# A change to a kernel

A Trainium2 kernel in raw Bass. Each change is traced through the code before it is run; then its result is given, and at the end why.

## The inputs

From the reference program:

~~~python
kernel_name = 'mk_seq_postln_d1_jaxref_r4_7e9052'
~~~

The reference program's inputs, by name, type and shape:

~~~text
L0_attn_x: float32 [8, 1024, 256]
L0_attn_Wq: float32 [256, 256]
L0_attn_bq: float32 [256]
L0_attn_Wk: float32 [256, 256]
L0_attn_bk: float32 [256]
L0_attn_Wv: float32 [256, 256]
L0_attn_bv: float32 [256]
L0_attn_Wo: float32 [256, 256]
L0_attn_bo: float32 [256]
L0_attn_gamma: float32 [256]
L0_attn_beta: float32 [256]
L0_ffn_w_gate: float32 [704, 256]
L0_ffn_w_up: float32 [704, 256]
L0_ffn_w_down: float32 [256, 704]
~~~

## The kernel

This version passes the check below. Parts that the changes do not touch are left out, as marked.

~~~python
from contextlib import ExitStack
import concourse.bass as bass
from concourse import mybir
F32 = mybir.dt.float32
F32R = mybir.dt.float32r
F16 = mybir.dt.float16
BF16 = mybir.dt.bfloat16
U16 = mybir.dt.uint16
U32 = mybir.dt.uint32
I32 = mybir.dt.int32
ALU = mybir.AluOpType
ACT = mybir.ActivationFunctionType
AX = mybir.AxisListType
P = 128
BLK = 16
HD = 16
EPS_K = 1e-6
EPS_LN = 1e-5
SCALE_MIN = 1e-12
NUDGE = 1.0 + 2.0 ** -21
F16_ONE = 2.0 ** -14
ROUND_HALF = 0x100
ROUND_MASK = 0xFE00
def after(eng, sem, count):
    if not (isinstance(count, int) and count <= 0):
        eng.wait_ge(sem, count)
def build(nc, x, Wq, bq, Wk, bk, Wv, bv, Wo, bo, gamma, beta, w_gate, w_up, w_down, out):
    B, S, D = x.shape
    I = w_gate.shape[0]
    KT = D // P
    TPB = S // P
    T = B * TPB
    HALF = TPB // 2
    LAG = 4
    STEPS = 6
    NP = TPB // 2
    IH = I // 2
    VW = D + I
    VB, VC = VW // BLK, 8
    DB, IB = D // BLK, I // BLK
    XC = D // P
    HC = VC - XC
# ... lines 43 to 45 left out
    with ExitStack() as ctx:
        def sb(name, shape, dt=F32):
            return ctx.enter_context(nc.sbuf_tensor(name, shape, dt))
        def sem(name):
            return ctx.enter_context(nc.semaphore(name))
# ... lines 51 to 67 left out
        ARENA = 16960
        arena = sb("arena", [P, ARENA])
        at = [0]
        def take(words):
            at[0] += words
            assert at[0] <= ARENA, at[0]
            return arena[:, at[0] - words:at[0]]
# ... lines 75 to 91 left out
        z1 = take(2 * D).rearrange("p (j d) -> p j d", j=2)
        w1 = take(2 * 2 * D).rearrange("p (s j d) -> p s j d", s=2, j=2)
        xbeta = take(TPB * D).rearrange("p (j d) -> p j d", d=D)
        st1, st2 = (take(12).rearrange("p (j n) -> p j n", j=2) for _ in range(2))
        mv1 = take(4).rearrange("p (j n) -> p j n", j=2)
        mv2 = take(8).rearrange("p (s j n) -> p s j n", s=2, j=2)
        ve1, rstd1, nmr1 = (take(2) for _ in range(3))
        ve2, rstd2, nmr2 = (take(4).rearrange("p (s j) -> p s j", s=2) for _ in range(3))
        at[0] = 0
        am, sn, s14, inv = (take(2 * VB).rearrange("p (s n) -> p s n", s=2) for _ in range(4))
# ... lines 102 to 113 left out
        NW = 2 * I * D // P + D * I // P
# ... lines 115 to 122 left out
        wam, wsn, ws14, winv = wsmall
        rows_st = w1.rearrange("p s j d -> p (s j d)")[0:2, 0:3 * D + P]
        def halves(y):
            return y.bitcast(BF16).rearrange("p (n two) -> p n two", two=2)[:, :, 1]
        def blocks(a):
            return a.rearrange("p (g e) -> p g e", e=BLK)
        def each(a):
            return a.unsqueeze(2).broadcast_to([P, a.shape[1], BLK])
        xT_hi, xT_lo = (a[:, :].rearrange("p (k n) -> p k n", k=KT) for a in (actT_hi, actT_lo))
        vT_hi, vT_lo = (a[:, :].rearrange("p (s c n) -> p s c n", s=2, c=VC) for a in (actT_hi, actT_lo))
        def f32(a):
            return a.bitcast(F32)
        ps = [ctx.enter_context(nc.psum_tensor(f"bank{i}", [P, 512], F32)) for i in range(8)]
# ... lines 136 to 149 left out
        x_plus = sem("x_plus")
        o_ps, y1_s, st1_s, mv1_s, ve1_s, rstd1_s, nmr1_s, z1_s, zg_s, w1_s = (
            sem(n) for n in ("o_ps", "y1_done", "st1_done", "mv1_done", "ve1_done", "rstd1_done", "nmr1_done", "z1_done",
                             "zg_done", "w1_done"))
        st2_s, mv2_s, ve2_s, rstd2_s, nmr2_s, x1_s = (
            sem(n) for n in ("st2_done", "mv2_done", "ve2_done", "rstd2_done", "nmr2_done", "x1_done"))
        phase_a = sem("phase_a")
# ... lines 157 to 164 left out
        GU_TILES = 2 * I // P
        DW = KT * I
        CH = [(0, DW), (DW, DW + 6 * D), (DW + 6 * D, NW)]
        WG = []
# ... lines 169 to 176 left out
        W_BANKS = (2, 3, 6, 7)
        def wg_view(g):
            _, cols, hi, _ = WG[g]
            v = ps[W_BANKS[g % 4]][:, 0:len(cols) * P]
            return v if len(hi.shape) == 2 else v.rearrange("p (k n) -> p k n", n=P)
        def there(t):
            return not isinstance(t, int) or 0 <= t < T
        def joint(n):
            return there(n) or there(n - LAG)
        def columns(n):
            return 0 if there(n) else D, VW if there(n - LAG) else D
        def chunks(n):
            return 0 if there(n) else XC, VC if there(n - LAG) else XC
        def bank_chunks(n):
            c0, c1 = chunks(n)
            return [(ps[4 + a // 4][:, a % 4 * P:(a % 4 + b - a) * P].rearrange("p (k n) -> p k n", n=P), a, b)
                    for a, b in ((c0, min(c1, 4)), (4, c1)) if a < b]
# ... lines 194 to 226 left out
        def _(pe):
            def split_product(dst, stat, mov, n, begun=False):
                for k in range(n):
                    (sh, sl), (mh, ml) = stat(k), mov(k)
                    nc.tensor.matmul(dst, sl, mh, start=(k == 0 and not begun), stop=False)
                    nc.tensor.matmul(dst, sh, ml, start=False, stop=False)
                    last = nc.tensor.matmul(dst, sh, mh, start=False, stop=(k == n - 1))
                return last
            def x_transpose(t0, r):
                for j in (2 * r, 2 * r + 1):
                    if j % 2 == 0:
                        pe.wait_ge(x_in[r], t0 * 2 + 16)
                    after(pe, xT_lo_s, t0 + (j - 1))
                    for k in range(KT):
                        last = nc.tensor.transpose(ps[j % 2][:, k * P:(k + 1) * P], xin[:, j, k * P:(k + 1) * P],
                                                   ident[:, :])
                    last.then_inc(xT_ps, 1)
            def kv_project(t0, r):
                for j in (2 * r, 2 * r + 1):
                    pe.wait_ge(xT_lo_s, t0 + (j + 1))
                    after(pe, k_act, t0 + 2 * r)
                    after(pe, v_s, t0 + 2 * r)
                    c = slice(j * P, (j + 1) * P)
                    nc.tensor.matmul(ps[2 + j % 2][:, :], rows[:, 3 * D:], rows[:, 0:2 * D], start=True, stop=False)
                    split_product(ps[2 + j % 2][:, :], lambda k: (xT_hi[:, k, c], xT_lo[:, k, c]),
                                  lambda k: (wkv_hi[:, k, :], wkv_lo[:, k, :]), KT, begun=True).then_inc(kv_ps, 1)
            def kv_accumulate(t0, r):
                pe.wait_ge(k_hat, t0 + (2 * r + 2))
                if r == 0:
                    after(pe, kvt_s, t0)
                for jj in range(2):
                    j = 2 * r + jj
                    for m in range(KT):
                        last = nc.tensor.matmul(ps[4 + m][:, 0:P], vb[:, r % 3, jj, m * P:(m + 1) * P],
                                                khat[:, r % 2, jj, m * P:(m + 1) * P],
                                                start=(j == 0), stop=(j == TPB - 1))
                    last.then_inc(kv_acc, 1)
            def q_project(t0, g):
                for m in range(KT):
                    u = KT * g + m
                    if u < 2:
                        after(pe, y1_s, t0 + (u - 1))
                    else:
                        pe.wait_ge(q_act, t0 + (2 * (u - 1)))
                    c = slice(g * 512, (g + 1) * 512)
                    split_product(ps[6 + u % 2][:, :],
                                  lambda k: (wq_hi[:, k, m * P:(m + 1) * P], wq_lo[:, k, m * P:(m + 1) * P]),
                                  lambda k: (xT_hi[:, k, c], xT_lo[:, k, c]), KT).then_inc(q_ps, 2)
            def kv_out(t0):
                for m in range(KT):
                    pe.wait_ge(kvt_s, t0 + (4 * (m + 1)))
                    pe.wait_ge(q_act, t0 + (6 + 2 * m))
                    nc.tensor.matmul(ps[6 + m][:, 0:D], kvt[:, m, :], wo_sb[:, m, :],
                                     start=True, stop=True).then_inc(mo_ps, 4)
            def attend(t0, r):
                for j in (2 * r, 2 * r + 1):
# ... lines 283 to 292 left out
                    last.then_inc(o_ps, 1)
            def batch(t0, new=True, old=True, more=True):
                for s in range(STEPS):
                    if new and s < NP:
                        kv_project(t0, s)
                    if new and s < 2:
                        x_transpose(t0, s + 2)
                    if old and s < NP:
                        attend(t0 - TPB, s)
                    if new and s >= NP:
                        q_project(t0, s - NP)
                    if new and s >= 2:
                        kv_accumulate(t0, s - 2)
                if more:
                    x_transpose(t0 + TPB, 0)
                if new:
                    kv_out(t0)
                if more:
                    x_transpose(t0 + TPB, 1)
# ... lines 312 to 315 left out
            pe.wait_ge(rows_s, 2)
            batch(0, old=False)
            pe.wait_ge(k_act, TPB)
            pe.wait_ge(v_s, TPB)
# ... lines 320 to 333 left out
            def gate_up(t, s, half):
                after(pe, h_s, 2 * t + (half - 1))
                for w in range(2):
                    c = slice(w * I + half * IH, w * I + (half + 1) * IH)
                    last = split_product(ps[2 * half + w][:, 0:IH], lambda k: (vT_hi[:, s, k, :], vT_lo[:, s, k, :]),
                                         lambda k: (wgu_hi[:, k, c], wgu_lo[:, k, c]), KT)
                last.then_inc(gu_ps, 1)
            def turn(n, s):
                c0, c1 = chunks(n)
                pe.wait_ge(deq_s, n + 1)
                after(pe, vT_lo_s, n)
                for c in range(c0, c1):
                    last = nc.tensor.transpose(ps[4 + c // 4][:, (c % 4) * P:(c % 4 + 1) * P],
                                               va[:, s, c * P:(c + 1) * P], ident[:, :])
                last.then_inc(vT_ps, 1)
            def down(t, s):
                after(pe, r3_s, t - 1)
                rows = [min(P, I - k * P) for k in range(HC)]
                js = s
                split_product(ps[6 + s][:, 0:D],
                              lambda k: (vT_hi[0:rows[k], js, XC + k, :], vT_lo[0:rows[k], js, XC + k, :]),
                              lambda k: (wd_hi[0:rows[k], k, :], wd_lo[0:rows[k], k, :]), HC).then_inc(dn_ps, 1)
            def step(t, n):
                if joint(t):
                    pe.wait_ge(vT_lo_s, t + 1)
                if there(t):
                    gate_up(t, n % 2, 0)
                if joint(t + 1):
                    turn(t + 1, (n + 1) % 2)
                if there(t):
                    gate_up(t, n % 2, 1)
                if there(t - LAG):
                    down(t - LAG, n % 2)
# ... lines 367 to 376 left out
        def _(act):
            for i, row in enumerate((bk, bv, bo)):
                act.dma_start(rows_st[:, i * D:(i + 1) * D], row.partition_broadcast(2)).then_inc(rows_in, 16)
            act.dma_start(beta_b[:, :], beta.partition_broadcast(P)).then_inc(rows_in, 16)
            act.dma_start(bq_c[:, :], bq.rearrange("(m p) -> p m", p=P), allow_slow_non_contiguous=True).then_inc(consts_in, 16)
            act.dma_start(wo_sb[:, :, :], Wo.rearrange("(k p) n -> p k n", p=P)).then_inc(consts_in, 16)
            act.dma_start(gamma_b[:, :], gamma.partition_broadcast(P)).then_inc(consts_in, 16)
            nc.scalar.preload_act_table_set("natural_log_exp_and_others")
            def first_highs():
                x_high(0, 0)
                act.wait_ge(rows_st_s, 1)
                nc.scalar.activation(rows_hi[:, :], rows_st, ACT.Copy).then_inc(rows_hi_s, 1)
                x_high(0, 1)
                act.wait_ge(watt_in, 48)
                nc.scalar.activation(wkv_hi[:, :, :], wkv_st, ACT.Copy).then_inc(watt_hi, 1)
                nc.scalar.activation(wq_hi[:, :, :], wq_st, ACT.Copy).then_inc(watt_hi, 1)
                act.wait_ge(consts_in, 3 * 16)
            def w_f16_chunk(c):
                a, b = CH[c]
                act.wait_ge(w_scaled, c + 1)
                nc.scalar.activation(wqn[:, a:b], halves(wy[:, a:b]), ACT.Copy, scale=F16_ONE).then_inc(w_f16, 1)
            def x_high(t0, r):
                for j in (2 * r, 2 * r + 1):
                    act.wait_ge(xT_ps, t0 + (j + 1))
                    nc.scalar.activation(xT_hi[:, :, j * P:(j + 1) * P],
                                         ps[j % 2][:, 0:D].rearrange("p (k n) -> p k n", k=KT),
                                         ACT.Copy).then_inc(xT_hi_s, 1)
            def k_maps(t0, r, jj):
                act.wait_ge(kv_ps, t0 + (2 * r + jj + 1))
                nc.scalar.activation(kexp[:, jj, :], ps[2 + jj][:, 0:D], ACT.Exp)
                nc.scalar.activation(krelu[:, jj, :], ps[2 + jj][:, 0:D], ACT.Relu).then_inc(k_act, 1)
            def k_squares(t0, r):
                act.wait_ge(k_feat, t0 + (2 * r + 2))
                nc.scalar.activation(ksq, kf[:, r % 2, :], ACT.Square).then_inc(k_sq, 2)
            def k_seeds(t0, r):
                act.wait_ge(k_ssq, t0 + (2 * r + 2))
                nc.scalar.activation(klog, ssq, ACT.Ln, bias=eps_k[:, :]).then_inc(k_log, 2)
                act.wait_ge(k_log, t0 + (2 * r + 2))
                nc.scalar.activation(kseed, klog, ACT.Exp, scale=-0.5).then_inc(k_seed, 2)
            def q_maps(t0, u):
                act.wait_ge(q_ps, t0 + (2 * (u + 1)))
                after(act, q_feat, t0 + (2 * (u - 1)))
                b = bq_c[:, u % KT:u % KT + 1]
                nc.scalar.activation(qexp[:, u % 2, :], ps[6 + u % 2][:, :], ACT.Exp, bias=b)
                nc.scalar.activation(qrelu[:, u % 2, :], ps[6 + u % 2][:, :], ACT.Relu, bias=b).then_inc(q_act, 2)
            def ln1_apply(t0, r):
                act.wait_ge(nmr1_s, t0 + (2 * r + 2))
                for jj in range(2):
                    last = nc.scalar.activation(z1[:, jj, :], y1[:, r % 2, jj, :], ACT.Identity,
                                                scale=rstd1[:, jj:jj + 1], bias=nmr1[:, jj:jj + 1])
                last.then_inc(z1_s, 2)
            def ln2_apply(t0, r):
                act.wait_ge(nmr2_s, t0 + (2 * r + 2))
                for jj in range(2):
                    nc.scalar.activation(resid[:, bass.ds(t0 + (2 * r + jj), 1), :, :].rearrange("p t g e -> p (t g e)"),
                                         w1[:, r % 2, jj, :], ACT.Identity, scale=rstd2[:, r % 2, jj:jj + 1],
                                         bias=nmr2[:, r % 2, jj:jj + 1]).then_inc(x1_s, 1)
            def batch(t0, new=True, old=True, more=True, weights=False):
                u0 = t0 - TPB
                for s in range(STEPS):
                    if new and s < NP:
                        k_maps(t0, s, 0)
                    if new and s < NP:
                        k_maps(t0, s, 1)
                    if new and 0 <= s - 1 < NP:
                        k_seeds(t0, s - 1)
                    if new and s < 2:
                        x_high(t0, s + 2)
                    if new and s >= NP:
                        q_maps(t0, 2 * (s - NP))
                        q_maps(t0, 2 * (s - NP) + 1)
                    if more and s == STEPS - 1:
                        x_high(t0 + TPB, 0)
                    if old and 3 <= s < STEPS - 1:
                        ln2_apply(u0, s - 3)
                    if old and 0 < s < NP:
                        ln1_apply(u0, s - 1)
                    if old and s == STEPS - 1:
                        ln1_apply(u0, NP - 1)
                    if new and s < NP:
                        k_squares(t0, s)
                    if not new:
                        begin(s)
                    if weights and 0 <= s - 2 < len(CH):
                        w_f16_chunk(s - 2)
                if new:
                    for m in range(KT):
                        act.wait_ge(mo_ps, t0 + (4 * (m + 1)))
                        nc.scalar.activation(mo[:, m, :], ps[6 + m][:, 0:D], ACT.Copy).then_inc(mo_sb, 4)
                if more:
                    x_high(t0 + TPB, 1)
                if old:
                    ln2_apply(u0, 2)
                    ln2_apply(u0, 3)
            first_highs()
            batch(0, old=False, weights=True)
            for g, (_, _, hi, _) in enumerate(WG):
                act.wait_ge(wT_ps, g + 1)
                nc.scalar.activation(hi, wg_view(g), ACT.Copy).then_inc(wT_hi, 1)
            with act.Fori(1, B - 1) as b:
                batch(b * TPB)
            batch(T - TPB, more=False)
            nc.scalar.drain().then_inc(phase_a, 1)
            nc.scalar.preload_act_table_set("silu_and_others")
            def to_f16(n, s):
                a, b = columns(n)
                act.wait_ge(scaled, n + 1)
                after(act, deq_s, n - 1)
                nc.scalar.activation(vq[:, s, :].bitcast(F16)[:, a:b], halves(vy[:, s, a:b]), ACT.Copy,
                                     scale=F16_ONE).then_inc(f16_s, 1)
            def high(n, s):
                act.wait_ge(vT_ps, n + 1)
                if there(n - 2):
                    after(act, gu_ps, 2 * n - 2)
                after(act, dn_ps, n - LAG - 1)
                parts = bank_chunks(n)
                for view, a, b in parts:
                    nc.scalar.activation(vT_hi[:, s, a:b, :], view, ACT.Copy).then_inc(vT_hi_s, 3 - len(parts))
            def silu(t, half):
                act.wait_ge(gu_ps, 2 * t + (half + 1))
                after(act, h_s, 2 * t + (half - 1))
                nc.scalar.activation(gact[:, half, :], ps[2 * half][:, 0:IH], ACT.Silu).then_inc(g_act, 1)
            def ln3_apply(t, n):
                s = n % 2
                act.wait_ge(nmr3_s, t + 1)
                if s == 0:
                    after(act, stored[n // 2], (t - n) * 4)
                nc.scalar.activation(ob[:, n // 2, s, :], r3[:, s, :], ACT.Identity, scale=rstd3[:, s:s + 1],
                                     bias=nmr3[:, s:s + 1]).then_inc(ob_s, 1)
            def step(t, n):
                if there(t):
                    silu(t, 0)
                if joint(t + 1):
                    high(t + 1, (n + 1) % 2)
                if there(t):
                    silu(t, 1)
                if joint(t + 3):
                    to_f16(t + 3, (n + 1) % 2)
                if there(t - 6):
                    ln3_apply(t - 6, (n + 2) % 4)
            def begin(s):
                if s == 1:
                    act.wait_ge(phase_a, 4)
                    to_f16(0, 0)
                elif s == 2:
                    to_f16(1, 1)
                elif s == 3:
                    high(0, 0)
                    to_f16(2, 0)
            batch(T, new=False, more=False)
            for t in range(12):
                step(t, t % 4)
# ... lines 529 to 534 left out
        def _(dve):
# ... lines 536 to 539 left out
            def first_lows():
                dve.wait_ge(rows_in, 4 * 16)
                dve.wait_ge(small_set, 4)
                nc.vector.tensor_tensor(rows_st[:, 2 * D:3 * D], rows_st[:, 2 * D:3 * D], beta_b[0:2, :],
                                        ALU.subtract).then_inc(rows_st_s, 1)
                x_low(0, 0)
                dve.wait_ge(rows_hi_s, 1)
                nc.vector.tensor_tensor(rows[:, 0:3 * D], rows_st[:, 0:3 * D], f32(rows_hi[:, 0:3 * D]),
                                        ALU.subtract).then_inc(rows_lo_s, 1)
                nc.vector.tensor_copy(rows[:, 3 * D:], f32(rows_hi[:, 3 * D:])).then_inc(rows_s, 1)
                dve.wait_ge(rows_lo_s, 1)
                nc.vector.tensor_copy(rows[0:1, 0:3 * D], f32(rows_hi[0:1, 0:3 * D])).then_inc(rows_s, 1)
                x_low(0, 1)
                for i, (lo, hi, st) in enumerate(((wkv_lo, wkv_hi, wkv_st), (wq_lo, wq_hi, wq_st))):
                    dve.wait_ge(watt_hi, i + 1)
                    nc.vector.tensor_tensor(lo[:, :, :], st, f32(hi[:, :, :]), ALU.subtract).then_inc(watt_lo, 1)
            def scales_of(a, sn_, s14_, inv_, sem_sn, sem_sc, v):
                nc.vector.tensor_scalar(sn_, a, NUDGE / 6.0, SCALE_MIN * NUDGE, ALU.mult, ALU.max).then_inc(sem_sn, 1)
                nc.vector.tensor_scalar(s14_, a, 1.0 / 6.0 / F16_ONE, SCALE_MIN / F16_ONE, ALU.mult, ALU.max)
                dve.wait_ge(sem_sn, v)
                nc.vector.reciprocal(inv_, sn_).then_inc(sem_sc, 1)
            def half_up(q, sem_half, sem_round, v):
                nc.vector.tensor_scalar(q, q, ROUND_HALF, None, ALU.add).then_inc(sem_half, 1)
                dve.wait_ge(sem_half, v)
                nc.vector.tensor_scalar(q, q, ROUND_MASK, None, ALU.bitwise_and).then_inc(sem_round, 1)
            def w_scales(c):
                g = slice(CH[c][0] // BLK, CH[c][1] // BLK)
                dve.wait_ge(wffn_in, 5 * 16)
                nc.vector.tensor_reduce(wam[:, g], blocks(wraw[:, CH[c][0]:CH[c][1]]), AX.X, ALU.max,
                                        apply_absolute_value=True).then_inc(w_amax, 1)
                dve.wait_ge(w_amax, c + 1)
                scales_of(wam[:, g], wsn[:, g], ws14[:, g], winv[:, g], w_nudged, w_scale_s, c + 1)
            def w_round(c):
                dve.wait_ge(w_f16, c + 1)
                half_up(wqn[:, CH[c][0]:CH[c][1]].bitcast(U16), w_half, w_rounded, c + 1)
            def x_low(t0, r):
                for j in (2 * r, 2 * r + 1):
                    c = slice(j * P, (j + 1) * P)
                    dve.wait_ge(xT_hi_s, t0 + (j + 1))
                    nc.vector.tensor_tensor(xT_lo[:, :, c], ps[j % 2][:, 0:D].rearrange("p (k n) -> p k n", k=KT),
                                            f32(xT_hi[:, :, c]), ALU.subtract).then_inc(xT_lo_s, 1)
            def v_copy(t0, r, jj):
                if r == 3:
                    dve.wait_ge(kv_acc, t0 + 2)
                dve.wait_ge(k_act, t0 + (2 * r + jj + 1))
                nc.vector.tensor_copy(vb[:, r % 3, jj, :], ps[2 + jj][:, D:2 * D]).then_inc(v_s, 1)
            def k_features(t0, r):
                dve.wait_ge(k_act, t0 + (2 * r + 2))
                after(dve, k_hat, t0 + (2 * r - 2))
                nc.vector.scalar_tensor_tensor(out=kf[:, r % 2, :], in0=kexp.rearrange("p j c -> p (j c)"), scalar=1.0,
                                               in1=krelu.rearrange("p j c -> p (j c)"), op0=ALU.min,
                                               op1=ALU.add).then_inc(k_feat, 2)
            def k_sums(t0, r):
                dve.wait_ge(k_sq, t0 + (2 * r + 2))
                after(dve, k_norm, t0 + 2 * r)
                nc.vector.tensor_reduce(ssq, ksq.rearrange("p (g e) -> p g e", e=HD), AX.X, ALU.add).then_inc(k_ssq, 2)
            def k_newton(t0, r, part):
                v = t0 + (2 * r + 2)
                if part == 0:
                    dve.wait_ge(k_seed, v)
                    nc.vector.scalar_tensor_tensor(out=ku, in0=ssq, scalar=EPS_K, in1=kseed, op0=ALU.add,
                                                   op1=ALU.mult).then_inc(k_u, 2)
                elif part == 1:
                    dve.wait_ge(k_u, v)
                    nc.vector.scalar_tensor_tensor(out=kv_, in0=ku, scalar=-0.5, in1=kseed, op0=ALU.mult,
                                                   op1=ALU.mult).then_inc(k_v, 2)
                else:
                    dve.wait_ge(k_v, v)
                    nc.vector.scalar_tensor_tensor(out=knorm[:, r % 2, :], in0=kv_, scalar=1.5, in1=kseed, op0=ALU.add,
                                                   op1=ALU.mult).then_inc(k_norm, 2)
            def q_features(t0, u):
                dve.wait_ge(q_act, t0 + (2 * (u + 1)))
                nc.vector.scalar_tensor_tensor(out=qfT[:, u % KT, (u // KT) * 512:(u // KT + 1) * 512],
                                               in0=qexp[:, u % 2, :], scalar=1.0, in1=qrelu[:, u % 2, :],
                                               op0=ALU.min, op1=ALU.add).then_inc(q_feat, 2)
            def ln1_sum(t0, r):
                for jj in range(2):
                    j = 2 * r + jj
                    dve.wait_ge(o_ps, t0 + (j + 1))
                    if jj == 0:
                        dve.wait_ge(x_plus, t0 + (2 * r + 2))
                    nc.vector.tensor_tensor(y1[:, r % 2, jj, :], ps[6 + j % 2][:, 0:D], xbeta[:, j, :],
                                            ALU.add).then_inc(y1_s, 1)
            def ln_stats(t0, r, y, st, s_y, s_st):
                dve.wait_ge(s_y, t0 + (2 * r + 2))
                for jj in range(2):
                    nc.vector.bn_stats(st[:, jj, :], y[:, r % 2, jj, :]).then_inc(s_st, 1)
            def ln_means(t0, r, st, mv, s_st, s_mv):
                dve.wait_ge(s_st, t0 + (2 * r + 2))
                nc.vector.nop(nofuse=True)
                for jj in range(2):
                    nc.vector.bn_aggr(mv[:, jj, :], st[:, jj, :]).then_inc(s_mv, 1)
            def add_eps(t0, r, mv, eps, ve, s_mv, s_ve):
                dve.wait_ge(s_mv, t0 + (2 * r + 2))
                nc.vector.tensor_scalar(ve, mv[:, :, 1], eps, None, ALU.add).then_inc(s_ve, 2)
            def shift(t0, r, mv, rstd, nmr, s_rstd, s_nmr):
                dve.wait_ge(s_rstd, t0 + (2 * r + 2))
                nc.vector.scalar_tensor_tensor(out=nmr, in0=mv[:, :, 0], scalar=-1.0, in1=rstd, op0=ALU.mult,
                                               op1=ALU.mult).then_inc(s_nmr, 2)
            def ln2_shift(t0, r):
                shift(t0, r, mv2[:, r % 2, :, :], rstd2[:, r % 2, :], nmr2[:, r % 2, :], rstd2_s, nmr2_s)
            def batch(t0, new=True, old=True, more=True, weights=False):
                u0 = t0 - TPB
                for s in range(STEPS):
                    ln1, ln2, newton = old and s < NP, old and 2 <= s < STEPS - 1, new and 0 <= s - 1 < NP
                    if newton:
                        k_sums(t0, s - 1)
                    if new and s < NP:
                        v_copy(t0, s, 0)
                        v_copy(t0, s, 1)
                    if new and s < NP:
                        k_features(t0, s)
                    if newton:
                        k_newton(t0, s - 1, 0)
                    if ln2:
                        ln_stats(u0, s - 2, w1, st2, w1_s, st2_s)
                    if old and 0 < s < NP:
                        shift(u0, s - 1, mv1, rstd1, nmr1, rstd1_s, nmr1_s)
                    if old and s == 3:
                        ln2_shift(u0, 0)
                    if new and s < 2:
                        x_low(t0, s + 2)
                    if ln1:
                        ln1_sum(u0, s)
                    if newton:
                        k_newton(t0, s - 1, 1)
                    if ln2:
                        ln_means(u0, s - 2, st2, mv2[:, s % 2, :, :], st2_s, mv2_s)
                    if ln1:
                        ln_stats(u0, s, y1, st1, y1_s, st1_s)
                    if newton:
                        k_newton(t0, s - 1, 2)
                    if ln1:
                        ln_means(u0, s, st1, mv1, st1_s, mv1_s)
                    if ln2:
                        add_eps(u0, s - 2, mv2[:, s % 2, :, :], EPS_LN, ve2[:, s % 2, :], mv2_s, ve2_s)
                    if ln1:
                        add_eps(u0, s, mv1, EPS_K, ve1, mv1_s, ve1_s)
                    if old and s == NP:
                        shift(u0, s - 1, mv1, rstd1, nmr1, rstd1_s, nmr1_s)
                    if new and s == STEPS - 1:
                        dve.wait_ge(kv_acc, t0 + TPB)
                        for m in range(KT):
                            nc.vector.tensor_tensor(kvt[:, m, :], ps[4 + m][:, 0:P], headmask[:, :],
                                                    ALU.mult).then_inc(kvt_s, 4)
                    if new and s >= NP:
                        q_features(t0, 2 * (s - NP))
                    if old and s == NP:
                        ln2_shift(u0, 1)
                    if new and s >= NP:
                        q_features(t0, 2 * (s - NP) + 1)
                    if not new:
                        begin(s)
                    if weights and s < len(CH):
                        w_scales(s)
                    if weights and 0 <= s - 3 < len(CH):
                        w_round(s - 3)
                if more:
                    x_low(t0 + TPB, 0)
                if old:
                    ln2_shift(u0, 2)
                if more:
                    x_low(t0 + TPB, 1)
                if old:
                    ln_stats(u0, 3, w1, st2, w1_s, st2_s)
                    ln_means(u0, 3, st2, mv2[:, 1, :, :], st2_s, mv2_s)
                    add_eps(u0, 3, mv2[:, 1, :, :], EPS_LN, ve2[:, 1, :], mv2_s, ve2_s)
                    ln2_shift(u0, 3)
            first_lows()
            dve.wait_ge(consts_set, 4)
            batch(0, old=False, weights=True)
            for g, (_, _, hi, lo) in enumerate(WG):
                dve.wait_ge(wT_hi, g + 1)
                nc.vector.tensor_tensor(lo, wg_view(g), f32(hi), ALU.subtract).then_inc(wT_lo, 1)
            with dve.Fori(1, B - 1) as b:
                batch(b * TPB)
            batch(T - TPB, more=False)
            nc.vector.drain().then_inc(phase_a, 1)
            def x1(t):
                return resid[:, bass.ds(t, 1), :, :]
            def amax_x(n, s):
                after(dve, scale_s, n - 1)
                nc.vector.tensor_reduce(am[:, s, 0:DB], x1(n).rearrange("p t g e -> p (t g) e"), AX.X, ALU.max,
                                        apply_absolute_value=True).then_inc(am_s, 1 if there(n - LAG) else 2)
            def amax_h(n, s):
                after(dve, scale_s, n - 1)
                dve.wait_ge(h_s, 2 * n - (2 * LAG - 2))
                nc.vector.tensor_reduce(am[:, s, DB:VB], blocks(h[:, s, :]), AX.X, ALU.max,
                                        apply_absolute_value=True).then_inc(am_s, 1 if there(n) else 2)
            def joint_scales(n, s):
                a, b = (c // BLK for c in columns(n))
                dve.wait_ge(am_s, 2 * n + 2)
                after(dve, deq_s, n - 1)
                scales_of(am[:, s, a:b], sn[:, s, a:b], s14[:, s, a:b], inv[:, s, a:b], sn_s, scale_s, n + 1)
            def round_off(n, s):
                a, b = columns(n)
                dve.wait_ge(f16_s, n + 1)
                half_up(vq[:, s, :].bitcast(U16)[:, a:b], half_s, round_s, n + 1)
            def low(n, s):
                parts = bank_chunks(n)
                for i, (view, a, b) in enumerate(parts):
                    dve.wait_ge(vT_hi_s, 2 * n + 1 + i)
                    last = nc.vector.tensor_tensor(vT_lo[:, s, a:b, :], view, f32(vT_hi[:, s, a:b, :]), ALU.subtract)
                last.then_inc(vT_lo_s, 1)
            def gated(t, s, half):
                dve.wait_ge(g_act, 2 * t + (half + 1))
                if half == 0:
                    after(dve, scaled, t + (LAG - 1) if not isinstance(t, int) or t >= 2 else 0)
                nc.vector.tensor_tensor(h[:, s, half * IH:(half + 1) * IH], gact[:, half, :],
                                        ps[2 * half + 1][:, 0:IH], ALU.mult).then_inc(h_s, 1)
            def residual(t, s):
                dve.wait_ge(dn_ps, t + 1)
                after(dve, ob_s, t - 1)
                nc.vector.tensor_tensor(r3[:, s, :].unsqueeze(1), ps[6 + s][:, 0:D].unsqueeze(1),
                                        x1(t).rearrange("p t g e -> p t (g e)"), ALU.add).then_inc(r3_s, 1)
            def ln3_stats(t, s):
                dve.wait_ge(r3_s, t + 1)
                nc.vector.bn_stats(st3[:, s, :], r3[:, s, :]).then_inc(st3_s, 1)
            def ln3_mean(t, s):
                dve.wait_ge(st3_s, t + 1)
                nc.vector.nop(nofuse=True)
                nc.vector.bn_aggr(mv3[:, s, :], st3[:, s, :]).then_inc(mv3_s, 1)
            def ln3_var(t, s):
                dve.wait_ge(mv3_s, t + 1)
                nc.vector.tensor_scalar(ve3[:, s:s + 1], mv3[:, s, 1:2], EPS_LN, None, ALU.add).then_inc(ve3_s, 1)
            def step(t, n):
                s, o = n % 2, (n + 1) % 2
                done = there(t - 5)
                if joint(t + 2):
                    round_off(t + 2, s)
                if done:
                    residual(t - 5, o)
                if there(t + 4):
                    amax_x(t + 4, s)
                if there(t):
                    gated(t, s, 0)
                if done:
                    ln3_stats(t - 5, o)
                if joint(t + 1):
                    low(t + 1, o)
# ... lines 780 to 789 left out
            def begin(s):
                if s == 1:
                    dve.wait_ge(phase_a, 4)
                    nc.vector.memset(va[:, :, VW:VC * P], 0.0).then_inc(pad_s, 1)
                    dve.wait_ge(x1_s, 4)
                    amax_x(0, 0)
                    joint_scales(0, 0)
                elif s == 2:
                    amax_x(1, 1)
                    joint_scales(1, 1)
                    round_off(0, 0)
                elif s == 3:
                    amax_x(2, 0)
                    round_off(1, 1)
                    joint_scales(2, 0)
                    low(0, 0)
                elif s == 4:
                    amax_x(3, 1)
                    joint_scales(3, 1)
            batch(T, new=False, more=False)
            dve.wait_ge(x1_s, T)
            for t in range(12):
                step(t, t % 4)
            with dve.Fori(3, T // 4 - 1) as i:
                for n in range(4):
                    step(i * 4 + n, n)
            for t in range(T - 4, T + 6):
                step(t, t % 4)
        @block.gpsimd
        def _(pool):
            nc.gpsimd.memset(ident[:, :], 0.0).then_inc(consts_set, 1)
            pool.wait_ge(consts_set, 1)
            nc.gpsimd.affine_select(out=ident[:, :], in_=ident[:, :], compare_op=ALU.not_equal, fill=1.0, base=0,
                                    pattern=[[-1, P]], channel_multiplier=1).then_inc(consts_set, 1)
            pool.wait_ge(consts_set, 2)
            nc.gpsimd.memset(headmask[:, :], 1.0).then_inc(mask_s, 1)
            hm = headmask[:, :].rearrange("p (g e) -> p g e", e=HD)
            pool.wait_ge(mask_s, 1)
            nc.gpsimd.affine_select(out=hm, in_=hm, compare_op=ALU.is_ge, fill=0.0, base=0,
                                    pattern=[[-HD, P // HD], [0, HD]], channel_multiplier=1).then_inc(mask_s, 1)
            pool.wait_ge(mask_s, 2)
            nc.gpsimd.affine_select(out=hm, in_=hm, compare_op=ALU.is_ge, fill=0.0, base=HD - 1,
                                    pattern=[[HD, P // HD], [0, HD]], channel_multiplier=-1).then_inc(consts_set, 2)
            pool.wait_ge(small_set, 4)
            pool.wait_ge(consts_in, 3 * 16)
            pool.wait_ge(rows_in, 4 * 16)
            def w_scaled_chunk(c):
                a, b = CH[c]
                pool.wait_ge(w_scale_s, c + 1)
                nc.gpsimd.tensor_tensor(blocks(wy[:, a:b]), blocks(wraw[:, a:b]), each(winv[:, a // BLK:b // BLK]),
                                        ALU.mult).then_inc(w_scaled, 1)
            def w_deq_chunk(c):
                a, b = CH[c]
                pool.wait_ge(w_rounded, c + 1)
                nc.gpsimd.tensor_tensor(blocks(wa[:, a:b]), blocks(wqn[:, a:b]), each(ws14[:, a // BLK:b // BLK]),
                                        ALU.mult).then_inc(w_deq, 1)
            def x_bias(t0, r):
                pool.wait_ge(x_in[r], t0 * 2 + 16)
                after(pool, w1_s, t0 - TPB + (2 * r + 2))
                nc.gpsimd.tensor_tensor(xbeta[:, 2 * r:2 * r + 2, :], xin[:, 2 * r:2 * r + 2, :],
                                        beta_b[:, :].unsqueeze(1).broadcast_to([P, 2, D]),
                                        ALU.add).then_inc(x_plus, 2)
            def k_normalise(t0, r):
                pool.wait_ge(k_norm, t0 + (2 * r + 2))
                after(pool, kv_acc, t0 + (2 * r - 2))
                nc.gpsimd.tensor_tensor(khat[:, r % 2, :, :].rearrange("p j (g e) -> p (j g) e", e=HD),
                                        blocks(kf[:, r % 2, :]), each(knorm[:, r % 2, :]),
                                        ALU.mult).then_inc(k_hat, 2)
            def ln1_affine(t0, r):
                v = t0 + (2 * r + 2)
                pool.wait_ge(z1_s, v)
                nc.gpsimd.tensor_tensor(z1, z1, gamma_b[:, :].unsqueeze(1).broadcast_to([P, 2, D]),
                                        ALU.mult).then_inc(zg_s, 2)
                pool.wait_ge(zg_s, v)
                nc.gpsimd.tensor_tensor(w1[:, r % 2, :, :], z1, xbeta[:, 2 * r:2 * r + 2, :], ALU.add).then_inc(w1_s, 2)
            def root(t0, r, ve, rstd, s_ve, s_rstd):
                pool.wait_ge(s_ve, t0 + (2 * r + 2))
                nc.gpsimd.tensor_tensor(rstd, ve, mhalf[:, :].broadcast_to([P, 2]), ALU.pow).then_inc(s_rstd, 2)
            def batch(t0, new=True, old=True, more=True, weights=False):
                u0 = t0 - TPB
                for s in range(STEPS):
                    if new and 3 <= s <= NP:
                        k_normalise(t0, s - 1)
                    if old and s == NP:
                        root(u0, 2, ve2[:, 0, :], rstd2[:, 0, :], ve2_s, rstd2_s)
                    if old and 0 < s < NP:
                        ln1_affine(u0, s - 1)
                    if old and s == STEPS - 1:
                        ln1_affine(u0, NP - 1)
                    if new and 0 < s < 3:
                        k_normalise(t0, s - 1)
                    if old and 2 <= s < NP:
                        root(u0, s - 2, ve2[:, s % 2, :], rstd2[:, s % 2, :], ve2_s, rstd2_s)
                    if old and s < NP:
                        root(u0, s, ve1, rstd1, ve1_s, rstd1_s)
                    if new and s in (1, 2):
                        x_bias(t0, s - 1)
                    if new and s >= NP:
                        x_bias(t0, s - 2)
                    if old and s == STEPS - 1:
                        root(u0, 3, ve2[:, 1, :], rstd2[:, 1, :], ve2_s, rstd2_s)
                    if not new:
                        begin(s)
                    if weights and 0 <= s - 1 < len(CH):
                        w_scaled_chunk(s - 1)
                    if weights and 0 <= s - 3 < len(CH):
                        w_deq_chunk(s - 3)
            batch(0, old=False, weights=True)
            with pool.Fori(1, B - 1) as b:
                batch(b * TPB)
            batch(T - TPB, more=False)
            nc.gpsimd.drain().then_inc(phase_a, 1)
            def over_scales(n, s):
                pool.wait_ge(scale_s, n + 1)
                after(pool, f16_s, n - 1)
                if there(n - LAG):
                    last = nc.gpsimd.tensor_tensor(blocks(vy[:, s, D:VW]), blocks(h[:, s, :]), each(inv[:, s, DB:VB]),
                                                   ALU.mult)
                if there(n):
                    last = nc.gpsimd.tensor_tensor(blocks(vy[:, s, 0:D]),
                                                   resid[:, bass.ds(n, 1), :, :].rearrange("p t g e -> p (t g) e"),
                                                   each(inv[:, s, 0:DB]), ALU.mult)
                last.then_inc(scaled, 1)
            def dequantise(n, s):
                a, b = columns(n)
                pool.wait_ge(round_s, n + 1)
                after(pool, vT_ps, n - 1)
                nc.gpsimd.tensor_tensor(blocks(va[:, s, a:b]), blocks(vq[:, s, :].bitcast(F16)[:, a:b]),
                                        each(s14[:, s, a // BLK:b // BLK]), ALU.mult).then_inc(deq_s, 1)
            def ln3_root(t, s):
                pool.wait_ge(ve3_s, t + 1)
                nc.gpsimd.tensor_tensor(rstd3[:, s:s + 1], ve3[:, s:s + 1], mhalf[:, :], ALU.pow).then_inc(rstd3_s, 1)
                nc.gpsimd.tensor_tensor(nmean3[:, s:s + 1], mv3[:, s, 0:1], mone[:, :], ALU.mult).then_inc(nmean3_s, 1)
                pool.wait_ge(rstd3_s, t + 1)
                pool.wait_ge(nmean3_s, t + 1)
                nc.gpsimd.tensor_tensor(nmr3[:, s:s + 1], nmean3[:, s:s + 1], rstd3[:, s:s + 1],
                                        ALU.mult).then_inc(nmr3_s, 1)
            def step(t, n):
                if joint(t + 3):
                    over_scales(t + 3, (n + 1) % 2)
                if joint(t + 2):
                    dequantise(t + 2, n % 2)
                if there(t - 5):
                    ln3_root(t - 5, (n + 1) % 2)
            def begin(s):
                if s == 1:
                    pool.wait_ge(phase_a, 4)
                    over_scales(0, 0)
                elif s == 2:
                    over_scales(1, 1)
                    dequantise(0, 0)
                elif s == 3:
                    dequantise(1, 1)
                    over_scales(2, 0)
            batch(T, new=False, more=False)
            for t in range(12):
                step(t, t % 4)
            with pool.Fori(3, T // 4 - 1) as i:
                for n in range(4):
                    step(i * 4 + n, n)
            for t in range(T - 4, T + 6):
                step(t, t % 4)
_INS = ["L0_attn_x", "L0_attn_Wq", "L0_attn_bq", "L0_attn_Wk", "L0_attn_bk", "L0_attn_Wv", "L0_attn_bv", "L0_attn_Wo",
        "L0_attn_bo", "L0_attn_gamma", "L0_attn_beta", "L0_ffn_w_gate", "L0_ffn_w_up", "L0_ffn_w_down"]
def kernel(**inputs):
    import numpy as _np
    import concourse.bacc as _bacc
    from concourse import mybir as _mybir
    from concourse.bass_utils import run_bass_kernel_spmd as _run
    nc = _bacc.Bacc("TRN2", target_bir_lowering=False, num_devices=1)
    arrays, args = {}, []
    for name in _INS:
        a = _np.ascontiguousarray(inputs[name])
        arrays[f"in_{name}_dram"] = a
        args.append(nc.dram_tensor(f"in_{name}_dram", a.shape, _mybir.dt.from_np(a.dtype), kind="ExternalInput").ap())
    shape = inputs["L0_attn_x"].shape
    args.append(nc.dram_tensor("out_dram", shape, _mybir.dt.float32, kind="ExternalOutput").ap())
# ... lines 967 to 970 left out
~~~

## The check

Each version is built for the chip and then run in the instruction-level simulator with its race detector on. The run must end, and the outputs must be finite and agree with the reference within bounds. A version can fail by a data race, a semaphore race, a deadlock, NaN or inf, wrong values, a read of memory that it has not written, or a refusal by the build. The simulator fills memory that was never written with NaN and refuses most reads of bytes that still belong to an earlier tile.

## Change 1, to the kernel above

~~~diff
--- before.py
+++ after.py
@@ -449,10 +449,8 @@
                         x_high(t0 + TPB, 0)
                     if old and 3 <= s < STEPS - 1:
                         ln2_apply(u0, s - 3)
-                    if old and 0 < s < NP:
+                    if old and 0 <= s - 1 < NP:
                         ln1_apply(u0, s - 1)
-                    if old and s == STEPS - 1:
-                        ln1_apply(u0, NP - 1)
                     if new and s < NP:
                         k_squares(t0, s)
                     if not new:
@@ -647,19 +645,23 @@
                     if new and s < NP:
                         v_copy(t0, s, 0)
                         v_copy(t0, s, 1)
+                    if old and 0 < s < 3:
+                        shift(u0, s - 1, mv1, rstd1, nmr1, rstd1_s, nmr1_s)
                     if new and s < NP:
                         k_features(t0, s)
                     if newton:
                         k_newton(t0, s - 1, 0)
+                    if ln1 and s == 3:
+                        ln1_sum(u0, s)
+                    if old and s == 3:
+                        shift(u0, s - 1, mv1, rstd1, nmr1, rstd1_s, nmr1_s)
+                    if old and s == 3:
+                        ln2_shift(u0, s - 3)
                     if ln2:
                         ln_stats(u0, s - 2, w1, st2, w1_s, st2_s)
-                    if old and 0 < s < NP:
-                        shift(u0, s - 1, mv1, rstd1, nmr1, rstd1_s, nmr1_s)
-                    if old and s == 3:
-                        ln2_shift(u0, 0)
                     if new and s < 2:
                         x_low(t0, s + 2)
-                    if ln1:
+                    if ln1 and s != 3:
                         ln1_sum(u0, s)
                     if newton:
                         k_newton(t0, s - 1, 1)
@@ -671,6 +673,8 @@
                         k_newton(t0, s - 1, 2)
                     if ln1:
                         ln_means(u0, s, st1, mv1, st1_s, mv1_s)
+                    if old and s == NP:
+                        ln2_shift(u0, s - 3)
                     if ln2:
                         add_eps(u0, s - 2, mv2[:, s % 2, :, :], EPS_LN, ve2[:, s % 2, :], mv2_s, ve2_s)
                     if ln1:
@@ -684,8 +688,6 @@
                                                     ALU.mult).then_inc(kvt_s, 4)
                     if new and s >= NP:
                         q_features(t0, 2 * (s - NP))
-                    if old and s == NP:
-                        ln2_shift(u0, 1)
                     if new and s >= NP:
                         q_features(t0, 2 * (s - NP) + 1)
                     if not new:
@@ -698,12 +700,12 @@
                     x_low(t0 + TPB, 0)
                 if old:
                     ln2_shift(u0, 2)
+                    ln_stats(u0, 3, w1, st2, w1_s, st2_s)
+                    ln_means(u0, 3, st2, mv2[:, 1, :, :], st2_s, mv2_s)
+                    add_eps(u0, 3, mv2[:, 1, :, :], EPS_LN, ve2[:, 1, :], mv2_s, ve2_s)
                 if more:
                     x_low(t0 + TPB, 1)
                 if old:
-                    ln_stats(u0, 3, w1, st2, w1_s, st2_s)
-                    ln_means(u0, 3, st2, mv2[:, 1, :, :], st2_s, mv2_s)
-                    add_eps(u0, 3, mv2[:, 1, :, :], EPS_LN, ve2[:, 1, :], mv2_s, ve2_s)
                     ln2_shift(u0, 3)
             first_lows()
             dve.wait_ge(consts_set, 4)
@@ -868,26 +870,20 @@
             def batch(t0, new=True, old=True, more=True, weights=False):
                 u0 = t0 - TPB
                 for s in range(STEPS):
-                    if new and 3 <= s <= NP:
+                    if new and s == NP:
                         k_normalise(t0, s - 1)
-                    if old and s == NP:
-                        root(u0, 2, ve2[:, 0, :], rstd2[:, 0, :], ve2_s, rstd2_s)
-                    if old and 0 < s < NP:
+                    if old and s >= NP:
+                        root(u0, s - 2, ve2[:, s % 2, :], rstd2[:, s % 2, :], ve2_s, rstd2_s)
+                    if old and 0 <= s - 1 < NP:
                         ln1_affine(u0, s - 1)
-                    if old and s == STEPS - 1:
-                        ln1_affine(u0, NP - 1)
-                    if new and 0 < s < 3:
+                    if new and 0 < s < NP:
                         k_normalise(t0, s - 1)
                     if old and 2 <= s < NP:
                         root(u0, s - 2, ve2[:, s % 2, :], rstd2[:, s % 2, :], ve2_s, rstd2_s)
                     if old and s < NP:
                         root(u0, s, ve1, rstd1, ve1_s, rstd1_s)
-                    if new and s in (1, 2):
+                    if new and 0 <= s - 1 < NP:
                         x_bias(t0, s - 1)
-                    if new and s >= NP:
-                        x_bias(t0, s - 2)
-                    if old and s == STEPS - 1:
-                        root(u0, 3, ve2[:, 1, :], rstd2[:, 1, :], ve2_s, rstd2_s)
                     if not new:
                         begin(s)
                     if weights and 0 <= s - 1 < len(CH):
~~~

### Trace

1. The diff, hunk by hunk. `NP = TPB // 2` and `ln2_apply` running to r = 3 make NP = 4, TPB = 8, with STEPS = 6.
 - ACT `batch`: `ln1_apply(u0, 3)` moves from s = 5 to s = 4. It touches z1, y1, rstd1, nmr1 and z1_s.
 - DVE, first part: `shift` for LN1 at s = 1, 2 moves ahead of `k_features`. At s = 3 `ln1_sum(u0, 3)` now comes before `shift(u0, 2, ...)` and `ln2_shift(u0, 0)`, and all three precede `ln_stats(u0, 1, w1, ...)`. It touches y1, xbeta, banks 6 and 7, nmr1, nmr2 and y1_s.
 - DVE, s = 4: `ln2_shift(u0, 1)` moves up, before `add_eps(u0, 2, ...)`.
 - DVE tail: LN2 stats, means and eps of r = 3 go before `x_low(t0 + TPB, 1)`.
 - Pool: `k_normalise(2)` falls behind `ln1_affine(2)`; `ln1_affine(3)` moves to s = 4; the LN2 root of r = 3 is first at s = 5; `x_bias` of r = 2, 3 moves to s = 3, 4.

2. ACT move: does `ln1_apply(3)` at s = 4 overwrite z1 too early, or wait on something later? It waits for nmr1_s at u0+8. DVE gives that at s = 4 by `shift(u0, s - 1, mv1, ...)`, which waits for rstd1_s at u0+8. Pool gives that by `root(u0, 3, ve1, ...)` at s = 3, behind `ln1_affine(2)`, whose reads of z1 are then over, each Pool core being strict FIFO. No cycle, and z1 is free.

3. w1 slots: `ln1_affine(3)` writes w1[:, 1] at Pool s = 4, while ACT `ln2_apply(u0, 1)` reads w1[:, 1] at s = 4. ACT places `ln2_apply(1)` before `ln1_apply(3)`, and Pool waits for z1_s at u0+8. The Trainium skill's TensorE page gives ACT and DVE as strict FIFO, so the read has ended. For r = 2, w1[:, 0] is freed likewise by `ln2_apply(0)` before `ln1_apply(2)` at s = 3.

4. Pool `x_bias`: r = 2 at s = 3 waits for w1_s at t0-8+6 = u0+6, produced by `ln1_affine(2)` a few instructions earlier; r = 3 at s = 4 waits for u0+8, produced at s = 4. In batch 0 these targets are at most 0 and are skipped by `after`. x_plus still climbs 2, 4, 6, 8. The writes hit xbeta[:, 4:6] and [:, 6:8], whose last readers were those affines and the earlier `ln1_sum`.

5. Pool roots: r = 2 at s = 4 waits for ve2_s at u0+6 and r = 3 at s = 5 for u0+8; `s % 2` gives slots 0 and 1, as the DVE writes them. Is rstd2[:, 1] still read by `ln2_apply(1)`? `ln1_affine(3)` at s = 4 has waited for z1_s at u0+8, which follows `ln2_apply(1)`. Closed. rstd2[:, 0] is covered by z1_s at u0+6, after `ln2_apply(0)`.

6. Could the steady batch lock at s = 3? DVE runs k_sums(2), v_copy(3), k_features(3), k_newton(2, 0), ln1_sum(3). v_copy(3) needs kv_acc t0+2, from k_hat t0+2 at Pool s = 1. k_features(3) needs k_hat t0+4, Pool s = 2. ln1_sum needs o_ps u0+8 from PE attend at s = 3, behind kv_project(3), which needs v_s and k_act t0+6 from s = 2. Pool then meets `ln1_affine(2)` before `k_normalise(2)`; it needs ACT `ln2_apply(0)` and `ln1_apply(2)`, served by the two DVE shifts of s = 3. k_hat t0+6 is first wanted by PE at s = 4. No cycle in the printed lines.

7. DVE s = 4: ln2_shift(1) needs rstd2_s u0+4, from the Pool root at s = 3. Before it stand ln_stats(2) (w1_s u0+6, Pool s = 3) and newton(3). nmr2[:, 1] was last read by the preceding batch's `ln2_apply(3)`, ahead of later z1 increments on ACT. Closed. In the tail, ln_stats(3) waits for w1_s u0+8, Pool s = 4, and nothing in that chain needs x_low(next, 1).

8. The moved `ln1_sum(u0, 3)` writes `y1[:, r % 2, jj, :]`, so y1[:, 1]. That slot held r = 1, read by ACT `ln1_apply(u0, 1)` through `y1[:, r % 2, jj, :]` at ACT s = 2. What orders that read before the write? Earlier the write stood behind `shift(u0, 2)`: rstd1_s u0+6 comes from root(2) on Pool, issued after `ln1_affine(1)` had waited for z1_s u0+4. `ln_stats(u0, 1, w1, ...)` with w1_s u0+4 stood before it as well. Both now come after.

9. In a batch with new=True, another edge exists: `k_sums(t0, 2)` waits for k_sq t0+6, which ACT raises in `k_squares(2)`, placed after `ln1_apply(u0, 1)` at s = 2. ACT completes in order, so the read is over. Those batches are safe.

10. The last one is `batch(T, new=False, more=False)`, where k_sums, v_copy, k_features and newton are absent. With u0 = T-8, the DVE waits from the shift that releases the reader are:
 - s = 2: shift(1) waits rstd1_s u0+4, then increments nmr1_s to u0+4, which lets ACT start `ln1_apply(1)`;
 - ln_stats(0, w1) waits w1_s u0+2, meaning r = 0 only;
 - ln1_sum(2) waits o_ps u0+5, u0+6 and x_plus u0+6;
 - ln_means, ln_stats and add_eps wait st2_s, y1_s, st1_s, mv2_s, mv1_s, all DVE's own;
 - begin(2): am_s, sn_s and half_s are its own; `round_off(0, 0)` waits f16_s 1, from `to_f16(0, 0)` at ACT s = 1, before `ln1_apply(1)` at ACT s = 2;
 - s = 3: ln1_sum(3) waits o_ps u0+7, u0+8 and x_plus u0+8.

11. Do o_ps or x_plus carry ACT's progress? x_plus u0+8 was raised in the previous batch. o_ps comes from PE `attend(u0, 3)`, whose body is partly left out; its bank reuse needs y1_s, and its operands belong to the previous batch's q and kv products. Nothing printed gives PE a wait on z1_s, w1_s or an ACT event after `ln1_apply(1)`. `phase_a` and `x1_s` 4 in begin(1) belong to earlier work. So the ACT read of y1[:, 1] and the DVE write of y1[:, 1] are unordered in the last batch.

12. Does the neighbouring slot have the same hole? ln1_sum(2) writes y1[:, 0] after `shift(u0, 1)`: rstd1_s u0+4 follows `ln1_affine(0)`, hence z1_s u0+2. It is protected.

13. Weighing: no deadlock or illegal operand was found, and counts agree. The one fault is the y1[:, 1] write-after-read in the final `new=False` batch. Timing may let the read finish first, so values may be right, but an order-tracking race detector should report it. A hidden wait in `attend` is the only thing that could close it. The forecast is a data race.

Verdict before the run: it fails with a data race (chance of passing: 14 in 100).

### Result

The version failed with a data race.

~~~text
RaceCondition: Single-core race (core 0)
WRITE(arena) without proper synchronization with prior op READ(arena) which is Activation instruction #507, but this WRITE is only synchronized with Activation instructions through #506.
Prior Instruction I-2466 : ACT Activation wait:S[nmr1_done]>=60 out=[dt.float32@arena_set+13280:[[16960, 128], [1, 256]]] in=[dt.float32@arena_set+12768:[[16960, 128], [1, 256]], dt.float32@arena_set+16904:[[16960, 128], [1, 1]], dt.float32@arena_set+16902:[[16960, 128], [1, 1]], 0] func=ActivationFunctionType.Identity 
Current Instruction I-3595 : DVE TensorTensor wait:S[x_plus]>=64 out=[dt.float32@arena_set+12768:[[16960, 128], [1, 256]]] in=[dt.float32@bank6_set:[[512, 128], [1, 256]], dt.float32@arena_set+16352:[[16960, 128], [1, 256]]] op=AluOpType.add  update:S[y1_done]++1
~~~

## Trying a fix

Steps 8 and 10 found this. With T = 64 and u0 = 56, `nmr1_done>=60` marks `ln1_apply(u0, 1)` and `x_plus>=64` marks `ln1_sum(u0, 3)`; both touch the 256 words at 12768 of `arena`, in y1[:, 1]. The repair must order ACT's #507 before that write; z1_s at u0+4 does.

~~~diff
--- before.py
+++ after.py
@@ -612,4 +612,6 @@
                                                op0=ALU.min, op1=ALU.add).then_inc(q_feat, 2)
             def ln1_sum(t0, r):
+                if r == 3:
+                    dve.wait_ge(z1_s, t0 + (2 * r - 2))
                 for jj in range(2):
                     j = 2 * r + jj
~~~

The second activation of `ln1_apply(u0, 1)` raises z1_s to u0+4, so DVE now writes y1[:, 1] only after both reads. The required nmr1_s u0+4 comes from the DVE at s = 2, and ACT reaches that apply without anything from DVE s = 3, so no cycle is seen. Batches with new=True already had the order through k_sq. The remaining risk is a later fault in the final batch, hidden so far; the other reused slots traced closed. Chance of passing: 89 in 100.

The patched version passed the check.

The pass confirms that the added wait orders the pair, brings no deadlock and uncovers no second fault that the check finds; the patched version was not run on a chip. The patch cures the fault: in the last batch the DVE now holds `ln1_sum(u0, 3)` until ACT has finished `ln1_apply(u0, 1)`. That overlap is given up, and every move of the change stays. With new=True the wait repeats an order already there.

## Why change 1 failed

Before the change, `ln1_sum(3)` stood behind `shift(u0, 2)` and `ln_stats(u0, 1, w1, ...)`. Both waits pass only after Pool's `ln1_affine(1)` has seen z1_s at u0+4, so they protected y1[:, 1] without naming it.

The deciding rule, that engines run independently and unsynchronised access to the same memory is a real hazard, is in the Trainium skill's architecture overview. A chip could thus overwrite y1 under the read; whether it does is a matter of timing, not run.

The trace in hindsight. The forecast was right, by the right cause: steps 8, 9 and 10 hold. Step 11 partly rested on a guess about the left-out body of `attend` ("its operands belong to the previous batch's q and kv products"); the result settles that no wait there orders the pair. The patched version keeps the moves of steps 2, 4 and 5, the DVE order and the new place of `k_normalise(2)`. Its pass bears out that the change hid no other fault that the check finds.

To carry over. When a write into a reused buffer is moved ahead of waits on another engine's progress, list which of those waits ordered the old reads before it and check that some order remains. Repeat the check for every call of the routine with other flags, such as the epilogue call here, where the `new` branches and their incidental waits are absent.
